# Selective scan, rotary cross-attention, and a top-two mixture of experts

A Trainium2 kernel in raw Bass, and a series of changes to it. Each change is traced through the code, then its result is given.

The kernel works through four chunks of 512 tokens. Its `mixer` half does the projections, the convolution and a selective scan over 16 states, and its `second` half does cross-attention and the expert layers. Each engine runs its own queue through the same `SCHEDULE`, with `second` one chunk behind `mixer`: chunk 0's mixer is peeled off in front, a `Fori` loop covers the middle, and the last `second` is peeled off at the end. The PSUM banks are split between the halves, and rings such as `bbc`, `we` and `cbc` carry rows and weights that SP loads. All order between engines comes from semaphores that are never reset: `Signal.at(j, k)` turns a chunk and a count within it into the threshold `j * self.per + k`.

## The inputs

The reference program's inputs, by name, type and shape:

~~~text
x: float32 [2, 1024, 256]
ctx_1024: float32 [2, 64, 256]
L0_attn_norm_w: float32 [256]
L0_attn_in_proj_w: float32 [1024, 256]
L0_attn_conv_w: float32 [512, 4]
L0_attn_conv_b: float32 [512]
L0_attn_x_proj_w: float32 [48, 512]
L0_attn_dt_proj_w: float32 [512, 16]
L0_attn_dt_proj_b: float32 [512]
L0_attn_A_log: float32 [512, 16]
L0_attn_D: float32 [512]
L0_attn_out_proj_w: float32 [256, 512]
L0_xattn_W_qa: float32 [8, 256, 256]
L0_xattn_b_qa: float32 [8, 256]
L0_xattn_W_ka: float32 [8, 256, 256]
L0_xattn_b_ka: float32 [8, 256]
L0_xattn_W_va: float32 [8, 256, 256]
L0_xattn_b_va: float32 [8, 256]
L0_xattn_W_qt: float32 [8, 256, 256]
L0_xattn_b_qt: float32 [8, 256]
L0_xattn_W_kt: float32 [8, 256, 256]
L0_xattn_b_kt: float32 [8, 256]
L0_xattn_W_vt: float32 [8, 256, 256]
L0_xattn_b_vt: float32 [8, 256]
L0_xattn_W_o: float32 [8, 256, 256]
L0_xattn_b_o: float32 [8, 256]
L0_xattn_W_ffn: float32 [8, 256, 256]
L0_xattn_b_ffn: float32 [8, 256]
L0_xattn_gamma: float32 [8, 256]
L0_xattn_beta: float32 [8, 256]
L0_xattn_gating_factor: float32 [8]
L0_ffn_gate_w: float32 [8, 256]
L0_ffn_w1: float32 [8, 256, 256]
L0_ffn_b1: float32 [8, 256]
L0_ffn_w2: float32 [8, 256, 256]
L0_ffn_b2: float32 [8, 256]
L0_ffn_w3: float32 [8, 256, 256]
L0_ffn_b3: float32 [8, 256]
L0_ffn_sw1: float32 [256, 256]
L0_ffn_sb1: float32 [256]
L0_ffn_sw2: float32 [256, 256]
L0_ffn_sb2: float32 [256]
L0_ffn_sw3: float32 [256, 256]
L0_ffn_sb3: float32 [256]
~~~

## The kernel

This version passes the check below. Parts that the changes do not touch are left out, as marked.

~~~python
from contextlib import ExitStack
import numpy as np
import concourse.bass as bass
from concourse import mybir
F32 = mybir.dt.float32
I32 = mybir.dt.int32
U32 = mybir.dt.uint32
ALU = mybir.AluOpType
ACT = mybir.ActivationFunctionType
AX = mybir.AxisListType
P = 128
SEQS, SEQ = 2, 1024
DM = 256
KD = DM // P
DI = 2 * DM
Q = DI // P
NS = 16
RANK = 16
TAPS = 4
TC = 512
NT = TC // P
CHUNKS = SEQS * SEQ // TC
CPS = SEQ // TC
HEADS, HD = 8, 32
HB = HEADS // 2
CTX = 64
KEYS = 2 * CTX
EXPERTS = 8
ALL = EXPERTS + 1
WRING, CRING = 2, 3
EPS = 1e-5
LINEAR = 30.0
VEC = {}
_at = 0
for _name, _n in (("norm_w", KD), ("conv_w", Q * TAPS), ("conv_b", Q), ("dt_b", Q), ("skip", Q), ("A_log", Q * NS),
                  ("bq", HB), ("bq_swap", HB), ("bk", HB), ("bk_swap", HB), ("gamma", KD), ("beta", KD),
                  ("b1", ALL * KD), ("b3", ALL * KD), ("gate", 1)):
    VEC[_name] = (_at, _at + _n)
    _at += _n
VECS = _at
T_X1T, T_Q, T_S, T_PT = 0, 1, 3, 4
T_O3, T_RES3, T_LNT, T_FFN, T_GATE, T_COMB, T_EXP = 11, 12, 13, 14, 15, 16, 17
T_OUT = T_EXP + 2 * ALL + 1
PRE_TICKS = 4
def schedule():
    steps = [("pre", 0), ("am", 0), ("pre", 1), ("am", 1), ("pre", 2), ("am", 2), ("pre", 3), ("am", 3)]
    t = PRE_TICKS
    for n in range(NS):
        for half in range(2):
            steps += [("scan", n, half), ("am", t)]
            t += 1
    steps.append(("scan_end",))
    steps.append(("post",))
    steps += [("am", k) for k in range(t, T_OUT + 1)]
    return steps
SCHEDULE = schedule()
class Signal:
    def __init__(self, sem, per):
        self.sem, self.per = sem, per
    def at(self, j, k):
        return self.sem, j * self.per + k
def is_first(j):
    return isinstance(j, int) and j == 0
def block_kernel(nc, x, w_in, w_out, w_xp, w_dt, w_q, w_qs, w_k, w_ks, w_v, w_o, w_f, w_gate, experts, b2, vecs, rows,
                 ctx_t, rope_q, rope_k, out):
    ctx = ExitStack()
    with ctx:
        def sb(name, shape, dt=F32):
            return ctx.enter_context(nc.sbuf_tensor(name, shape, dt))
        def signal(name, per):
            s = Signal(ctx.enter_context(nc.semaphore(name)), per)
            signals[name] = s
            return s
        signals = {}
        ps = ctx.enter_context(nc.psum_tensor("ps", [P, 8, 512], F32))
        win = sb("win", [P, KD, 2 * DI])
        wout = sb("wout", [P, Q, DM])
        wxp = sb("wxp", [P, Q, RANK + 2 * NS])
        wdt = sb("wdt", [RANK, DI])
        wq = sb("wq", [P, KD, 2 * DM])
        wqs = sb("wqs", [P, KD, 2 * DM])
        wo = sb("wo", [P, KD, DM])
        wf = sb("wf", [P, KD, DM])
        wgate = sb("wgate", [P, KD, EXPERTS])
        b2s = sb("b2s", [ALL, DM])
        vec = sb("vec", [P, VECS])
        row = sb("row", [1, 4, DM])
        kblk = sb("kblk", [P, SEQS, HB * 2 * KEYS])
        vx = sb("vx", [P, SEQS, HEADS * (HD + 1)])
        conv = sb("conv", [P, Q, TAPS, P])
        ident = sb("ident", [P, P])
        ones = sb("ones", [1, P])
        iota_i = sb("iota_i", [P, EXPERTS], I32)
        iota8 = sb("iota8", [P, EXPERTS])
        keep = sb("keep", [P, CHUNKS])
        power = sb("power", [P, NT])
        neg_a = sb("neg_a", [P, Q * NS])
        half_b1 = sb("half_b1", [P, ALL * KD])
        ratio = sb("ratio", [P, 4])
# ... lines 100 to 164 left out
        brow_dram = nc.dram_tensor("brow_dram", (NS, TC), F32, kind="Internal").ap()
        comb_dram = nc.dram_tensor("comb_dram", (ALL, TC), F32, kind="Internal").ap()
        def col(name, i=0, n=1):
            a = VEC[name][0] + i
            return vec[:, a:a + n]
        one = lambda name: signal(name, 0)
        w_setup, w_mix, w_att = one("w_setup"), one("w_mix"), one("w_att")
        consts, ident_set, zeroed, iota_set = one("consts"), one("ident_set"), one("zeroed"), one("iota_set")
        setup_act, setup_dve, setup_pe = one("setup_act"), one("setup_dve"), one("setup_pe")
        kv_done, conv_set = one("kv_done"), one("conv_set")
        x_in = signal("x_in", 16)
        sq_done = signal("sq_done", 1)
# ... lines 177 to 191 left out
        ctok_done = signal("ctok_done", 1)
        brow_out = signal("brow_out", 16)
        bbc_in = [signal(f"bbc_in{s}", 16 * NS // 4) for s in range(2)]
        dp_ps = signal("dp_ps", Q)
        ymin_done = signal("ymin_done", Q)
# ... lines 197 to 202 left out
        da_done = signal("da_done", NS * Q)
        dbu_done = signal("dbu_done", NS)
        scan_done = signal("scan_done", NS * Q)
        ht_ps = signal("ht_ps", NS * NT)
# ... lines 207 to 255 left out
        ab_ps = signal("ab_ps", 2 * ALL)
        th_done = signal("th_done", 2 * ALL)
        ga_done = signal("ga_done", 2 * ALL)
        gac_done = signal("gac_done", 2 * EXPERTS)
        gm_done = signal("gm_done", 2 * ALL)
        hh_done = signal("hh_done", 2 * ALL)
        o_ps = signal("o_ps", 2 * ALL)
        xo_done = signal("xo_done", NT)
        fin_done = signal("fin_done", NT)
        out_store = signal("out_store", 16)
        block = ctx.enter_context(nc.Block())
        def streams(eng, mixer, second):
            def body(i, first, last):
                for kind, *which in SCHEDULE:
                    if kind == "am":
                        if not first:
                            second(i - 1, which[0])
                    elif not last:
                        mixer(i, kind, *which)
            body(0, True, False)
            with eng.Fori(1, CHUNKS, 1) as i:
                body(i, False, False)
            body(CHUNKS, False, True)
        @block.sync
        def _(sp):
            for dst, src in ((ctxt, ctx_t), (wk, w_k), (wks, w_ks), (wv, w_v)):
                sp.dma_start(dst, src.rearrange("(k p) n -> p k n", p=P)).then_inc(w_setup.sem, 16)
            sp.dma_start(ropek, rope_k.rearrange("a p n -> p a n")).then_inc(w_setup.sem, 16)
            sp.dma_start(row[:, :, :].rearrange("o a n -> o (a n)"), rows).then_inc(w_setup.sem, 16)
            sp.dma_start(vec[:, :], vecs).then_inc(w_setup.sem, 16)
            sp.dma_start(win[:, :, :], w_in.rearrange("(k p) n -> p k n", p=P)).then_inc(w_mix.sem, 16)
            sp.dma_start(wxp[:, :, :], w_xp.rearrange("(k p) n -> p k n", p=P)).then_inc(w_mix.sem, 16)
            sp.dma_start(wdt[:, :], w_dt).then_inc(w_mix.sem, 16)
            sp.dma_start(wout[:, :, :], w_out.rearrange("(k p) n -> p k n", p=P)).then_inc(w_mix.sem, 16)
            for dst, src in ((wq, w_q), (wqs, w_qs), (wo, w_o), (wf, w_f), (wgate, w_gate)):
                sp.dma_start(dst[:, :, :], src.rearrange("(k p) n -> p k n", p=P)).then_inc(w_att.sem, 16)
            sp.dma_start(b2s[:, :], b2).then_inc(w_att.sem, 16)
            def load_bbc(j, pair):
                if pair >= 2:
                    sp.wait_ge(*dbu_done.at(j, 2 * pair - 2))
                sp.dma_start(bbc[:, pair % 2, :, :].rearrange("p a t -> p (a t)"),
                             brow_dram[2 * pair:2 * pair + 2, :].rearrange("a t -> (a t)").partition_broadcast(P)
                             ).then_inc(bbc_in[pair % 2].sem, 16)
            def mixer(j, kind, n=0, half=0):
                if kind == "pre" and n == 0:
                    sp.wait_ge(*res_done.at(j, 0))
                    sp.dma_start(xt[:, :, :], x[bass.ds(j, 1)].rearrange("a t p d -> p (a t) d")
                                 ).then_inc(x_in.sem, 16)
                if kind == "pre" and n == 3:
                    sp.wait_ge(*brow_done.at(j, 1))
                    sp.dma_start(brow_dram, brow).then_inc(brow_out.sem, 16)
                    sp.wait_ge(*brow_out.at(j, 16))
                    load_bbc(j, 0)
                    load_bbc(j, 1)
                if kind == "scan" and half == 1 and n % 2 == 1 and n // 2 + 2 < NS // 2:
                    load_bbc(j, n // 2 + 2)
            def load_expert(j, e):
                if e >= WRING:
                    sp.wait_ge(*o_ps.at(j, 2 * (e - WRING) + 2))
                else:
                    sp.wait_ge(*o_ps.at(j, 0))
                sp.dma_start(we[:, e % WRING, :, :].rearrange("p a n -> p (a n)"), experts[e]
                             ).then_inc(we_in[e % WRING].sem, 16)
            def load_comb(j, e):
                if e >= CRING:
                    sp.wait_ge(*gac_done.at(j, 2 * (e - CRING) + 2))
                sp.dma_start(cbc[:, e % CRING, :], comb_dram[e, :].partition_broadcast(P)
                             ).then_inc(cbc_in[e % CRING].sem, 16)
            def second(j, t):
                if t == 0:
                    sp.wait_ge(*rot_done.at(j, 0))
                    sp.dma_start(rope[:, :, :], rope_q[bass.ds(j, 1)].rearrange("c a p t -> p (c a) t")
                                 ).then_inc(rope_in.sem, 16)
                if t == T_LNT:
                    for e in range(WRING):
                        load_expert(j, e)
                if t == T_COMB:
                    sp.wait_ge(*combt_done.at(j, 1))
                    sp.dma_start(comb_dram, combt[0:ALL, :]).then_inc(comb_out.sem, 16)
                    sp.wait_ge(*comb_out.at(j, 16))
                    for e in range(CRING):
                        load_comb(j, e)
                for e in range(ALL):
                    if t == T_EXP + 2 * e + 2:
                        if e + WRING < ALL:
                            load_expert(j, e + WRING)
                        if e + CRING < EXPERTS:
                            load_comb(j, e + CRING)
                if t == T_OUT:
                    sp.wait_ge(*fin_done.at(j, NT))
                    sp.dma_start(out[bass.ds(j, 1)].rearrange("a t p d -> p (a t) d"), xa[:, :, :]
                                 ).then_inc(out_store.sem, 16)
            streams(sp, mixer, second)
            sp.wait_ge(*out_store.at(CHUNKS, 0))
        @block.gpsimd
        def _(pool):
            pool.memset(ident[:, :], 0.0).then_inc(zeroed.sem, 1)
            pool.memset(ones[:, :], 1.0).then_inc(consts.sem, 1)
            pool.memset(power[:, :], -0.5).then_inc(consts.sem, 1)
            for c in range(CHUNKS):
                pool.memset(keep[:, c:c + 1], 0.0 if c % CPS == 0 else 1.0).then_inc(consts.sem, 1)
            pool.memset(kblk[:, :, :], 0.0).then_inc(consts.sem, 1)
            pool.memset(vx[:, :, :], 1.0).then_inc(consts.sem, 1)
            pool.memset(carry[:, :, :], 0.0).then_inc(consts.sem, 1)
            pool.memset(hist[:, :, :], 0.0).then_inc(consts.sem, 1)
            pool.memset(comb[:, :, :], 1.0).then_inc(consts.sem, 1)
            pool.iota(iota_i[:, :], pattern=[[1, EXPERTS]], base=0, channel_multiplier=0).then_inc(iota_set.sem, 1)
            pool.wait_ge(zeroed.sem, 1)
            pool.affine_select(out=ident[:, :], in_=ident[:, :], compare_op=ALU.not_equal, fill=1.0,
                               base=0, pattern=[[-1, P]], channel_multiplier=1).then_inc(ident_set.sem, 1)
            def mixer(j, kind, n=0, half=0):
                if kind == "pre" and n == 0:
                    pool.wait_ge(*ms_done.at(j, 1))
                    if is_first(j):
                        pool.wait_ge(consts.sem, 7 + CHUNKS)
                    pool.tensor_tensor(rms[:, :], ms[:, :], power[:, :], ALU.pow).then_inc(rms_done.sem, 1)
                if kind == "scan" and half == 0:
                    pool.wait_ge(*bbc_in[n // 2 % 2].at(j, 16 * (n // 4 + 1)))
                    pool.wait_ge(*v_done.at(j, Q))
                    pool.wait_ge(*scan_done.at(j, max(0, Q * (n - 1))))
                    pool.tensor_tensor(dbu[:, n % 2, :, :], v[:, :, :],
                                       bbc[:, n // 2 % 2, n % 2, :].rearrange("p (o t) -> p o t", o=1)
                                       .to_broadcast([P, Q, TC]), ALU.mult).then_inc(dbu_done.sem, 1)
                if kind == "post":
                    rstd_of(j, "x1")
            def rstd_of(j, k):
                pool.wait_ge(*norm[k]["ve"].at(j, 1))
                pool.tensor_tensor(rstd[k][:, :], ve[k][:, :], power[:, :], ALU.pow
                                   ).then_inc(norm[k]["rstd"].sem, 1)
            def second(j, t):
                if t in (T_Q, T_Q + 1):
                    for b in range(2 * (t - T_Q), 2 * (t - T_Q) + 2):
                        pool.wait_ge(*rot_done.at(j, 2 * b + 2))
                        pool.tensor_tensor(qr[:, b, :], qr[:, b, :], qtmp[:, b % 2, :], ALU.add
                                           ).then_inc(q_done.sem, 1)
                if t == T_RES3:
                    rstd_of(j, "xl")
                if t == T_FFN:
                    rstd_of(j, "x2")
                e, ib = divmod(t - T_EXP, 2)
                if 0 <= e < EXPERTS:
                    pool.wait_ge(*ga_done.at(j, 2 * e + ib + 1))
                    pool.wait_ge(*cbc_in[e % CRING].at(j, 16 * (e // CRING + 1)))
                    pool.wait_ge(*gm_done.at(j, max(0, 2 * e + ib - 1)))
                    pool.tensor_tensor(gac[:, ib, :], ga[:, ib, :], cbc[:, e % CRING, :], ALU.mult
                                       ).then_inc(gac_done.sem, 1)
                if t == T_OUT:
                    rstd_of(j, "xo")
            streams(pool, mixer, second)
        @block.scalar
        def _(act):
            act.preload_act_table(ACT.Exp)
# ... lines 408 to 410 left out
            def mixer(j, kind, n=0, half=0):
                if kind == "pre" and n == 0:
                    act.wait_ge(*x_in.at(j, 16))
                    act.wait_ge(*out_ps.at(j, 0))
                    for t in range(NT):
                        last = act.activation(xn[:, t, :], xt[:, t, :], ACT.Square, accum_out=ssq[:, t:t + 1])
                    last.then_inc(sq_done.sem, 1)
                if kind == "pre" and n == 1:
                    for k in range(KD):
                        act.wait_ge(*xnt_ps.at(j, k + 1))
                        act.activation(xnt[:, k, :], ps[:, k, :], ACT.Copy, scale=col("norm_w", k)
                                       ).then_inc(xnt_done.sem, 1)
                    for q in range(Q):
                        act.wait_ge(*xz_ps.at(j, Q + q + 1))
                        act.activation(sz[:, q, :], ps[:, (2 + q) % 4, :], ACT.Silu).then_inc(sz_done.sem, 1)
                if kind == "pre" and n == 2:
                    for q in range(Q):
                        act.wait_ge(*conv_ps.at(j, q + 1))
                        act.activation(u[:, q, :], ps[:, (2 + q) % 4, :], ACT.Silu, bias=col("conv_b", q)
                                       ).then_inc(u_done.sem, 1)
                    act.wait_ge(*xp_ps.at(j, 1))
                    act.activation(dtr, ps[0:RANK, 2, :], ACT.Copy).then_inc(dtr_done.sem, 1)
                    act.wait_ge(*xp_ps.at(j, 2))
                    act.wait_ge(*brow_out.at(j, 0))
                    act.activation(brow, ps[32:32 + NS, 3, :], ACT.Copy).then_inc(brow_done.sem, 1)
                if kind == "pre" and n == 3:
                    for q in range(Q):
                        act.wait_ge(*ymin_done.at(j, q + 1))
                        act.activation(delta[:, q, :], delta[:, q, :], ACT.Exp).then_inc(exp_done.sem, 1)
                    for q in range(Q):
                        act.wait_ge(*exp_done.at(j, q + 1))
                        act.activation(delta[:, q, :], delta[:, q, :], ACT.Ln, bias=1.0).then_inc(ln_done.sem, 1)
                if kind == "scan":
                    for q in range(2 * half, 2 * half + 2):
                        unit = n * Q + q
                        act.wait_ge(*delta_done.at(j, Q))
                        act.wait_ge(*scan_done.at(j, max(0, unit - 1)))
                        act.activation(ps[:, unit % 2, :], delta[:, q, :], ACT.Exp,
                                       scale=neg_a[:, q * NS + n:q * NS + n + 1]).then_inc(da_done.sem, 1)
                    if half == 1 and n >= 1:
                        save_carry(j, n - 1)
                if kind == "scan_end":
                    save_carry(j, NS - 1)
            def save_carry(j, n):
                act.wait_ge(*scan_done.at(j, Q * (n + 1)))
                act.activation(carry[:, n, :], hs[:, n % 2, :, TC - 1], ACT.Copy).then_inc(carry_done.sem, 1)
            def second(j, t):
                if t == T_X1T:
                    for k in range(KD):
                        act.wait_ge(*x1t_ps.at(j, k + 1))
                        act.activation(x1t[:, k, :], ps[:, 4 + k, :], ACT.Copy).then_inc(x1t_done.sem, 1)
                for tile in range(NT):
                    if t == T_S + 2 * tile:
                        if tile:
                            out_rows(j, tile - 1)
                        act.wait_ge(*sub_done.at(j, tile + 1))
                        act.activation(prob, prob, ACT.Exp, scale=HD ** -0.5).then_inc(p_done.sem, 1)
                    if t == T_PT + 2 * tile:
                        act.wait_ge(*pt_ps.at(j, tile + 1))
                        act.activation(probt.rearrange("p (a n) -> p a n", a=2), ps[:, 6:8, :], ACT.Copy
                                       ).then_inc(pt_done.sem, 1)
                if t == T_O3:
                    out_rows(j, NT - 1)
                if t == T_LNT:
                    for k in range(KD):
                        act.wait_ge(*xlt_ps.at(j, k + 1))
                        act.activation(x1t[:, k, :], ps[:, 4 + k, :], ACT.Identity, scale=col("gamma", k),
                                       bias=col("beta", k)).then_inc(xlt_done.sem, 1)
                if t == T_GATE:
                    for k in range(KD):
                        act.wait_ge(*x2t_ps.at(j, k + 1))
                        act.activation(x2t[:, k, :], ps[:, 4 + k, :], ACT.Copy).then_inc(x2t_done.sem, 1)
                    act.wait_ge(*ls_done.at(j, 1))
                    act.activation(el[:, :, :], ls[:, :, :], ACT.Exp).then_inc(el_done.sem, 1)
                if t == T_COMB:
                    act.wait_ge(*combt_ps.at(j, 1))
                    act.wait_ge(*comb_out.at(j, 0))
                    act.activation(combt[:, :], ps[0:ALL, 4, :], ACT.Copy).then_inc(combt_done.sem, 1)
                e, ib = divmod(t - T_EXP, 2)
                if 0 <= e < ALL:
                    c = 2 * e + ib
                    bias = half_b1[:, c:c + 1]
                    act.wait_ge(*ab_ps.at(j, c + 1))
                    act.wait_ge(*gm_done.at(j, max(0, c - 1)))
                    act.activation(ga[:, ib, :], ps[:, 4, :], ACT.Identity, scale=0.5, bias=bias
                                   ).then_inc(ga_done.sem, 1)
                    act.activation(th[:, ib, :], ps[:, 4, :], ACT.Tanh, scale=0.5, bias=bias
                                   ).then_inc(th_done.sem, 1)
            def out_rows(j, tile):
                act.wait_ge(*ont_ps.at(j, tile + 1))
                act.activation(ont[:, :, :], ps[:, 6, 0:DM].rearrange("p (k n) -> p k n", k=KD), ACT.Copy
                               ).then_inc(ont_done.sem, 1)
            streams(act, mixer, second)
        @block.tensor
        def _(pe):
            pe.wait_ge(w_setup.sem, 7 * 16)
            for s, w in enumerate((wk, wks)):
                for b in range(HB):
                    for k in range(KD):
                        last = pe.matmul(ps[:, 4 + s, b * P:(b + 1) * P], w[:, k, b * P:(b + 1) * P], ctxt[:, k, :],
                                         start=(k == 0), stop=(k == KD - 1))
            last.then_inc(setup_pe.sem, 1)
            pe.wait_ge(consts.sem, 7 + CHUNKS)
            for s in range(SEQS):
                for a in range(2):
                    o = ps[a * CTX:(a + 1) * CTX, 6, s * DM:(s + 1) * DM]
                    for k in range(KD):
                        pe.matmul(o, ctxt[:, k, s * CTX:(s + 1) * CTX], wv[:, k, a * DM:(a + 1) * DM],
                                  start=(k == 0), stop=False)
                    last = pe.matmul(o, ones[0:1, 0:CTX], row[0:1, a, :], start=False, stop=True)
            last.then_inc(setup_pe.sem, 1)
            def transposes(bank, src, tiles, sig):
                for t in range(tiles):
                    last = pe.transpose(ps[:, bank, t * P:(t + 1) * P], src(t), ident[:, :])
                last.then_inc(sig.sem, 1)
            def mixer(j, kind, n=0, half=0):
                if kind == "pre" and n == 1:
                    if is_first(j):
                        pe.wait_ge(ident_set.sem, 1)
                        pe.wait_ge(w_mix.sem, 4 * 16)
                        pe.wait_ge(conv_set.sem, 1)
                    pe.wait_ge(*xn_done.at(j, 1))
                    pe.wait_ge(*res_done.at(j, 0))
                    for k in range(KD):
                        transposes(k, lambda t: xn[:, t, k * P:(k + 1) * P], NT, xnt_ps)
                    pe.wait_ge(*xnt_done.at(j, KD))
                    for m in range(2 * Q):
                        if m >= Q:
                            pe.wait_ge(*xi_done.at(j, m - Q + 1))
                        for k in range(KD):
                            last = pe.matmul(ps[:, (2 + m) % 4, :], win[:, k, m * P:(m + 1) * P], xnt[:, k, :],
                                             start=(k == 0), stop=(k == KD - 1))
                        last.then_inc(xz_ps.sem, 1)
                if kind == "pre" and n == 2:
                    pe.wait_ge(*hist_in.at(j, 1))
                    for q in range(Q):
                        pe.wait_ge(*sz_done.at(j, q + 1))
                        for k in range(TAPS):
                            last = pe.matmul(ps[:, (2 + q) % 4, :], conv[:, q, k, :], xi[:, q, k:k + TC],
                                             start=(k == 0), stop=(k == TAPS - 1))
                        last.then_inc(conv_ps.sem, 1)
                    pe.wait_ge(*u_done.at(j, Q))
                    for s in range(2):
                        for q in range(Q):
                            last = pe.matmul(ps[32 * s:32 * s + NS, 2 + s, :], wxp[:, q, s * NS:(s + 1) * NS], u[:, q, :],
                                             start=(q == 0), stop=(q == Q - 1))
                        last.then_inc(xp_ps.sem, 1)
                    for t in range(NT):
                        for q in range(Q):
                            last = pe.matmul(ps[:, 0, t * NS:(t + 1) * NS], u[:, q, t * P:(t + 1) * P],
                                             wxp[:, q, 2 * NS:3 * NS], start=(q == 0), stop=(q == Q - 1))
                    last.then_inc(xp_ps.sem, 1)
                if kind == "pre" and n == 3:
                    pe.wait_ge(*dtr_done.at(j, 1))
                    pe.wait_ge(*brow_done.at(j, 1))
                    pe.wait_ge(*ctok_done.at(j, 1))
                    for q in range(Q):
                        pe.matmul(ps[:, (1 + q) % 4, :], wdt[:, q * P:(q + 1) * P], dtr,
                                  start=True, stop=True).then_inc(dp_ps.sem, 1)
                if kind == "scan" and n >= 1:
                    state_rows(j, n - 1, half)
                if kind == "scan_end":
                    state_rows(j, NS - 1, 0)
                    state_rows(j, NS - 1, 1)
                if kind == "post":
                    if is_first(j):
                        pe.wait_ge(w_att.sem, 6 * 16)
                        pe.wait_ge(kv_done.sem, 2)
                    pe.wait_ge(*y_done.at(j, NS * NT))
                    for q in range(Q):
                        transposes(q, lambda t: yacc[:, t, q * P:(q + 1) * P], NT, yt_ps)
                    pe.wait_ge(*yg_done.at(j, Q))
                    for t in range(NT):
                        for q in range(Q):
                            last = pe.matmul(ps[:, t // 2, t % 2 * DM:(t % 2 + 1) * DM], v[:, q, t * P:(t + 1) * P],
                                             wout[:, q, :], start=(q == 0), stop=(q == Q - 1))
                        last.then_inc(out_ps.sem, 1)
            def state_rows(j, n, half):
                for t in range(2 * half, 2 * half + 2):
                    pe.wait_ge(*scan_done.at(j, Q * (n + 1)))
                    pe.wait_ge(*y_done.at(j, max(0, n * NT + t - 1)))
                    transposes(2 + t % 2, lambda q: hs[:, n % 2, q, t * P:(t + 1) * P], Q, ht_ps)
            def second(j, t):
                if t == T_X1T:
                    pe.wait_ge(*x1_done.at(j, NT))
                    pe.wait_ge(*xo_done.at(j, 0))
                    pe.wait_ge(*hh_done.at(j, 0))
                    for k in range(KD):
                        transposes(4 + k, lambda t: x1[:, t, k * P:(k + 1) * P], NT, x1t_ps)
                if t in (T_Q, T_Q + 1):
                    pe.wait_ge(*x1t_done.at(j, KD))
                    for b in range(2 * (t - T_Q), 2 * (t - T_Q) + 2):
                        for s, w in enumerate((wq, wqs)):
                            o = 2 * b + s
                            if o >= 4:
                                pe.wait_ge(*rot_done.at(j, o - 3))
                            for k in range(KD):
                                last = pe.matmul(ps[:, 4 + (2 + o) % 4, :], w[:, k, b * P:(b + 1) * P], x1t[:, k, :],
                                                 start=(k == 0), stop=(k == KD - 1))
                            last.then_inc(q_ps.sem, 1)
                for tile in range(NT):
                    if t == T_S + 2 * tile:
                        pe.wait_ge(*q_done.at(j, HB))
                        pe.wait_ge(*rot_done.at(j, 2 * HB))
                        if tile:
                            pe.wait_ge(*on_done.at(j, tile))
                            pe.wait_ge(*xa_done.at(j, tile - 1))
                        for b in range(HB):
                            last = pe.matmul(ps[:, 4 + b // 2, b % 2 * 2 * KEYS:(b % 2 + 1) * 2 * KEYS],
                                             qr[:, b, tile * P:(tile + 1) * P],
                                             kblk[:, bass.ds(j // CPS, 1), b * 2 * KEYS:(b + 1) * 2 * KEYS]
                                             .rearrange("p a n -> p (a n)"), start=True, stop=True)
                        last.then_inc(s_ps.sem, 1)
                        if tile:
                            turn_out(j, tile - 1)
                    if t == T_PT + 2 * tile:
                        if tile:
                            out_proj(j, tile - 1)
                        pe.wait_ge(*p_done.at(j, tile + 1))
                        for h in range(HEADS):
                            last = pe.transpose(ps[:, 6 + h // 4, h % 4 * P:(h % 4 + 1) * P],
                                                prob[:, h * KEYS:(h + 1) * KEYS], ident[:, :])
                        last.then_inc(pt_ps.sem, 1)
                        pe.wait_ge(*pt_done.at(j, tile + 1))
                        for h in range(HEADS):
                            c = slice(h * (HD + 1), (h + 1) * (HD + 1))
                            last = pe.matmul(ps[:, 4, c], probt[:, h * P:(h + 1) * P],
                                             vx[:, bass.ds(j // CPS, 1), c].rearrange("p a n -> p (a n)"),
                                             start=True, stop=True)
# ... lines 640 to 698 left out
            def out_cols(tile):
                return ps[:, 6 + tile // 2, tile % 2 * DM:(tile % 2 + 1) * DM]
            def turn_out(j, tile):
                pe.wait_ge(*on_done.at(j, tile + 1))
                transposes(6, lambda k: on[:, k * P:(k + 1) * P], KD, ont_ps)
            def out_proj(j, tile):
                pe.wait_ge(*ont_done.at(j, tile + 1))
                pe.wait_ge(*sub_done.at(j, min(tile + 2, NT)))
                for k in range(KD):
                    pe.matmul(ps[:, 5, 0:DM], ont[:, k, :], wo[:, k, :], start=(k == 0), stop=False)
                pe.matmul(ps[:, 5, 0:DM], ones[0:1, :], row[0:1, 2, :], start=False, stop=True
                          ).then_inc(ao_ps.sem, 1)
            streams(pe, mixer, second)
        @block.vector
        def _(dve):
# ... lines 714 to 737 left out
            for s in range(SEQS):
                for g in range(4):
# ... lines 740 to 742 left out
                    if g % 2:
                        last = dve.tensor_scalar(o, i, ratio[r, 2:3], None, ALU.mult)
                    else:
                        last = dve.tensor_copy(o, i)
            last.then_inc(kv_done.sem, 1)
            dve.wait_ge(setup_pe.sem, 2)
            for s in range(SEQS):
                last = dve.tensor_copy(vx[:, s, :].rearrange("p (h d) -> p h d", h=HEADS)[:, :, 0:HD],
                                       ps[:, 6, s * DM:(s + 1) * DM].rearrange("p (h d) -> p h d", h=HEADS))
            last.then_inc(kv_done.sem, 1)
            def mixer(j, kind, n=0, half=0):
                if kind == "pre" and n == 0:
# ... lines 755 to 790 left out
                if kind == "scan" and half == 0:
                    for q in range(Q):
# ... lines 793 to 796 left out
                        dve.wait_ge(*da_done.at(j, unit + 1))
                        dve.wait_ge(*dbu_done.at(j, n + 1))
                        if n >= 2:
                            dve.wait_ge(*ht_ps.at(j, (n - 1) * NT))
# ... lines 801 to 807 left out
                if kind == "post":
                    for q in range(Q):
                        dve.wait_ge(*yt_ps.at(j, q + 1))
                        dve.wait_ge(*dbu_done.at(j, NS))
                        dve.scalar_tensor_tensor(out=v[:, q, :], in0=u[:, q, :], scalar=col("skip", q),
                                                 in1=ps[:, q, :], op0=ALU.mult, op1=ALU.add).then_inc(yd_done.sem, 1)
# ... lines 814 to 822 left out
            def sum_states(j, n):
                for t in range(NT):
                    c = ctok[:, t, n:n + 1]
                    dve.wait_ge(*ht_ps.at(j, n * NT + t + 1))
                    if n == 0:
                        dve.wait_ge(*ctok_done.at(j, 1))
                        dve.wait_ge(*xz_ps.at(j, 2 * Q))
                        dve.tensor_scalar(yacc[:, t, :], ps[:, 2 + t % 2, :], c, None, ALU.mult).then_inc(y_done.sem, 1)
                    else:
                        dve.wait_ge(*y_done.at(j, (n - 1) * NT + t + 1))
                        dve.scalar_tensor_tensor(out=yacc[:, t, :], in0=ps[:, 2 + t % 2, :], scalar=c,
                                                 in1=yacc[:, t, :], op0=ALU.mult, op1=ALU.add).then_inc(y_done.sem, 1)
# ... lines 835 to 853 left out
            def residual(j, tile):
                dve.wait_ge(*ao_ps.at(j, tile + 1))
                if tile == 0:
                    dve.wait_ge(*out_store.at(j, 0))
                dve.tensor_tensor(xa[:, tile, :], ps[:, 5, 0:DM], x1[:, tile, :], ALU.add).then_inc(xa_done.sem, 1)
            def second(j, t):
                if t in (T_Q, T_Q + 1):
                    for b in range(2 * (t - T_Q), 2 * (t - T_Q) + 2):
                        for s, bias in enumerate(("bq", "bq_swap")):
# ... lines 863 to 867 left out
                            if s == 1:
                                dve.wait_ge(*q_done.at(j, max(0, b - 1)))
                            dve.scalar_tensor_tensor(out=(qtmp[:, b % 2, :] if s else qr[:, b, :]),
                                                     in0=ps[:, 4 + (2 + o) % 4, :], scalar=col(bias, b),
                                                     in1=rope[:, s, :], op0=ALU.add, op1=ALU.mult
# ... lines 873 to 909 left out
                if 0 <= e < ALL:
                    c = 2 * e + ib
                    dve.wait_ge(*th_done.at(j, c + 1))
                    if e < EXPERTS:
                        dve.wait_ge(*gac_done.at(j, c + 1))
                    else:
                        dve.wait_ge(*ga_done.at(j, c + 1))
                    dve.wait_ge(*hh_done.at(j, max(0, c - 1)))
                    dve.scalar_tensor_tensor(out=gm[:, ib, :], in0=th[:, ib, :], scalar=1.0,
                                             in1=(gac if e < EXPERTS else ga)[:, ib, :],
                                             op0=ALU.add, op1=ALU.mult).then_inc(gm_done.sem, 1)
                    dve.wait_ge(*gm_done.at(j, c + 1))
# ... lines 922 to 965 left out
            streams(dve, mixer, second)
        return signals
def _swap(a):
    return a.reshape(*a.shape[:-1], -1, 2)[..., ::-1].reshape(a.shape)
def _pairs(a, t):
    n = a.shape[0]
    return np.concatenate([a.reshape(n, HEADS, HD), t.reshape(n, HEADS, HD)], axis=2).reshape(n, 2 * DM)
def _rope_tables(positions):
    inv = (1.0 / 10000.0 ** (np.arange(0, HD, 2, dtype=np.float32) / np.float32(HD))).astype(np.float32)
    freqs = positions.astype(np.float32)[:, None] * inv[None, :]
    emb = np.concatenate([freqs, freqs], axis=-1).T
    sign = np.where(np.arange(HD) % 2 == 0, -1.0, 1.0).astype(np.float32)[:, None]
    cos, sin = np.cos(emb).astype(np.float32), (np.sin(emb) * sign).astype(np.float32)
    return np.stack([np.tile(cos, (P // HD, 1)), np.tile(sin, (P // HD, 1))])
def _layout(I):
    A = {k: np.asarray(v) for k, v in I.items()}
# ... lines 982 to 1001 left out
    arrays = {
# ... lines 1003 to 1012 left out
        "rope_k": _rope_tables(np.tile(np.arange(CTX), SEQS)),
    }
    return {k: np.ascontiguousarray(v) for k, v in arrays.items()}
def kernel(**inputs):
    import concourse.bacc as bacc
    from concourse.bass_utils import run_bass_kernel_spmd
    nc = bacc.Bacc("TRN2", target_bir_lowering=False, num_devices=1)
    arrays = _layout(inputs)
    args = [nc.dram_tensor(f"in_{n}", a.shape, mybir.dt.from_np(a.dtype), kind="ExternalInput").ap()
            for n, a in arrays.items()]
    out = nc.dram_tensor("out", (CHUNKS, NT, P, DM), F32, kind="ExternalOutput").ap()
    block_kernel(nc, *args, out)
    r = run_bass_kernel_spmd(nc, [{f"in_{n}": a for n, a in arrays.items()}], core_ids=[0])
    return r.results[0]["out"].reshape(SEQS, SEQ, DM)
~~~

## The check

Each version is built for the chip and then run in the instruction-level simulator with its race detector on. The run must end, and the outputs must be finite and agree with the reference within bounds. A version can fail by a data race (a PSUM bank conflict among them), a semaphore race, a deadlock, NaN or inf, wrong values, a read of memory that it has not written, or a refusal by the build. The simulator fills memory that was never written with NaN and refuses most reads of bytes that still belong to an earlier tile.

## Change 1, to the kernel above

~~~diff
--- before.py
+++ after.py
@@ -291,8 +291,11 @@
                 sp.dma_start(dst[:, :, :], src.rearrange("(k p) n -> p k n", p=P)).then_inc(w_att.sem, 16)
             sp.dma_start(b2s[:, :], b2).then_inc(w_att.sem, 16)
             def load_bbc(j, pair):
+                sp.wait_ge(*brow_out.at(j, 16))
                 if pair >= 2:
                     sp.wait_ge(*dbu_done.at(j, 2 * pair - 2))
+                else:
+                    sp.wait_ge(*dbu_done.at(j, 0))
                 sp.dma_start(bbc[:, pair % 2, :, :].rearrange("p a t -> p (a t)"),
                              brow_dram[2 * pair:2 * pair + 2, :].rearrange("a t -> (a t)").partition_broadcast(P)
                              ).then_inc(bbc_in[pair % 2].sem, 16)
@@ -303,8 +306,9 @@
                                  ).then_inc(x_in.sem, 16)
                 if kind == "pre" and n == 3:
                     sp.wait_ge(*brow_done.at(j, 1))
+                    for s in range(2):
+                        sp.wait_ge(*bbc_in[s].at(j, 0))
                     sp.dma_start(brow_dram, brow).then_inc(brow_out.sem, 16)
-                    sp.wait_ge(*brow_out.at(j, 16))
                     load_bbc(j, 0)
                     load_bbc(j, 1)
                 if kind == "scan" and half == 1 and n % 2 == 1 and n // 2 + 2 < NS // 2:
@@ -319,6 +323,8 @@
             def load_comb(j, e):
                 if e >= CRING:
                     sp.wait_ge(*gac_done.at(j, 2 * (e - CRING) + 2))
+                else:
+                    sp.wait_ge(*gac_done.at(j, 0))
                 sp.dma_start(cbc[:, e % CRING, :], comb_dram[e, :].partition_broadcast(P)
                              ).then_inc(cbc_in[e % CRING].sem, 16)
             def second(j, t):
~~~

The change adds waits on SP to `load_bbc`, `load_comb` and the step that stores `brow`, and moves the `brow_out` wait into `load_bbc`. Two things are to be checked: whether every added threshold is reached by work that does not itself wait on a later SP instruction, and whether each load from `brow_dram` still follows the full completion of that chunk's store into it.

In chunk 0 the thresholds with `k` of 0 are 0. For later j, SP reaches `dbu_done.at(j, 0)`, 16·j, past `brow_done.at(j, 1)`. ACT posts that after chunk j-1's `scan_end`, where `save_carry` waits for `scan_done` of 64·j, and DVE's scan steps wait `dbu_done.at(j, n + 1)` up to 16. `bbc_in[s].at(j, 0)` is 64·j: pairs 0 to 7 give each slot four loads of 16, all issued earlier on SP. `gac_done.at(j, 0)` is 16·j. SP has passed `combt_done.at(j, 1)`, which ACT posts after waiting for `gm_done` of 16 in chunk j-1, and DVE's step c = 15 there waited for 16 of `gac_done`. No threshold needs a later SP instruction.

One store a chunk writes `brow_dram` and adds 16. `load_bbc` asks for 16·j + 16, and earlier chunks supply only 16·j, so all 16 must arrive. The Trainium skill, "DMA: Bandwidth & Descriptors", says only the full 16 means the data landed. The store itself waits until both slots' earlier loads have finished reading.

Verdict: it passes the check.

Result: the version passed the check.

## Change 2, to the kernel above

~~~diff
--- before.py
+++ after.py
@@ -58,7 +58,7 @@
     def __init__(self, sem, per):
         self.sem, self.per = sem, per
     def at(self, j, k):
-        return self.sem, j * self.per + k
+        return self.sem, j * self.per + k + 1
 def is_first(j):
     return isinstance(j, int) and j == 0
 def block_kernel(nc, x, w_in, w_out, w_xp, w_dt, w_q, w_qs, w_k, w_ks, w_v, w_o, w_f, w_gate, experts, b2, vecs, rows,
@@ -349,6 +349,9 @@
             sp.wait_ge(*out_store.at(CHUNKS, 0))
         @block.gpsimd
         def _(pool):
+            for s in signals.values():
+                if s.per:
+                    pool.sem_inc(s.sem, 1)
             pool.memset(ident[:, :], 0.0).then_inc(zeroed.sem, 1)
             pool.memset(ones[:, :], 1.0).then_inc(consts.sem, 1)
             pool.memset(power[:, :], -0.5).then_inc(consts.sem, 1)
~~~

The change raises every threshold returned by `Signal.at` by one and has the Pool queue add one to each semaphore with a nonzero `per` at its start. Two things are to be checked: whether every semaphore waited on through `at` receives exactly one such extra increment, and whether semaphores also incremented by DMAs or other engines take `pool.sem_inc` without a race or a stuck wait.

`signals[name] = s` records every object that `signal` makes, before `nc.Block()` is entered, and Pool's loop visits each entry once. Objects from `one` have `per` of 0 and are skipped. The printed waits on them use bare numbers, such as `w_mix.sem, 4 * 16`, and never `at`. Every other object gets one increment for the whole run, and `at` adds one to the absolute threshold, not one per chunk. So `x_in.at(j, 16)` asks for 16·j + 17, and j + 1 loads plus Pool's one make exactly that.

Increments add up in any order, and the waits are at-least waits. For an old threshold T the new one is T + 1: with Pool's increment present it needs T real ones, without it T + 1, never fewer than T. A DMA wait of 17 therefore still needs all 16 shares. The loop heads Pool's queue, before any Pool wait, so it depends on no engine. SP's `res_done.at(0, 0)`, now 1, opens on it alone, and `out_store.at(CHUNKS, 0)`, now 65, meets 64 + 1.

Verdict: it passes the check.

Result: the version passed the check.

## Change 3, on top of change 2

~~~diff
--- before.py
+++ after.py
@@ -58,7 +58,7 @@
     def __init__(self, sem, per):
         self.sem, self.per = sem, per
     def at(self, j, k):
-        return self.sem, j * self.per + k + 1
+        return self.sem, j * self.per + k
 def is_first(j):
     return isinstance(j, int) and j == 0
 def block_kernel(nc, x, w_in, w_out, w_xp, w_dt, w_q, w_qs, w_k, w_ks, w_v, w_o, w_f, w_gate, experts, b2, vecs, rows,
~~~

The change returns `Signal.at` to `j * self.per + k` while the `pool.sem_inc` loop at the start of the Pool queue stays. Two things are to be checked: whether a wait such as `xnt_done.at(j, KD)` still implies that all the producer's counted instructions have finished, and whether a wait such as `x_in.at(j, 16)` still implies that the whole DMA has landed.

In chunk 0 `xnt_done.at(j, KD)` is 2, and ACT adds one per copy. With Pool's increment the count is 2 after the first copy, so PE may read `xnt[:, 1, :]` before it is written. This place is broken.

The x load adds 16 to `x_in`, and ACT waits for 16. Fifteen shares and Pool's one satisfy it, so part of `xt` may be missing. This place is broken too.

Both still need something from another queue. Pool's first chunk step does not. It waits `ms_done.at(j, 1)`, which is 1 in chunk 0, and Pool's own loop has already posted that. `consts` reaches 7 + CHUNKS = 11 from Pool's own memsets. Then `pool.tensor_tensor(rms[:, :], ms[:, :], power[:, :], ALU.pow)` runs. No Pool line writes `ms`, nor do the printed "pre" 0 steps of SP and ACT, and PE has none, which leaves DVE. DVE's steps start behind `setup_pe` of 2, which PE posts after seven loads and its setup matmuls. Nothing holds Pool for them, so it reads `ms` unwritten.

Verdict: it reads memory that it has not written, or goes out of bounds.

Result: the version read memory that it had not written, or went out of bounds.

~~~text
RuntimeError: Attempt to read data for sbuf tensor ms (id: 44) accessed memory that's uninitialized
~~~

## Change 4, to the kernel above

This one passes the check and is taken as given; a later change starts from it.

~~~diff
--- before.py
+++ after.py
@@ -598,6 +598,8 @@
                     for k in range(KD):
                         transposes(4 + k, lambda t: x1[:, t, k * P:(k + 1) * P], NT, x1t_ps)
                 if t in (T_Q, T_Q + 1):
+                    if j is 0:
+                        pe.wait_ge(w_att.sem, 6 * 16)
                     pe.wait_ge(*x1t_done.at(j, KD))
                     for b in range(2 * (t - T_Q), 2 * (t - T_Q) + 2):
                         for s, w in enumerate((wq, wqs)):
~~~

## Change 5, on top of change 4

This one passes the check and is taken as given; later changes start from it.

~~~diff
--- before.py
+++ after.py
@@ -366,7 +366,7 @@
             def mixer(j, kind, n=0, half=0):
                 if kind == "pre" and n == 0:
                     pool.wait_ge(*ms_done.at(j, 1))
-                    if is_first(j):
+                    if j is 0:
                         pool.wait_ge(consts.sem, 7 + CHUNKS)
                     pool.tensor_tensor(rms[:, :], ms[:, :], power[:, :], ALU.pow).then_inc(rms_done.sem, 1)
                 if kind == "scan" and half == 0:
@@ -598,8 +598,6 @@
                     for k in range(KD):
                         transposes(4 + k, lambda t: x1[:, t, k * P:(k + 1) * P], NT, x1t_ps)
                 if t in (T_Q, T_Q + 1):
-                    if j is 0:
-                        pe.wait_ge(w_att.sem, 6 * 16)
                     pe.wait_ge(*x1t_done.at(j, KD))
                     for b in range(2 * (t - T_Q), 2 * (t - T_Q) + 2):
                         for s, w in enumerate((wq, wqs)):
~~~

## Change 6, on top of change 5

~~~diff
--- before.py
+++ after.py
@@ -291,8 +291,11 @@
                 sp.dma_start(dst[:, :, :], src.rearrange("(k p) n -> p k n", p=P)).then_inc(w_att.sem, 16)
             sp.dma_start(b2s[:, :], b2).then_inc(w_att.sem, 16)
             def load_bbc(j, pair):
+                sp.wait_ge(*brow_out.at(j, 16))
                 if pair >= 2:
                     sp.wait_ge(*dbu_done.at(j, 2 * pair - 2))
+                else:
+                    sp.wait_ge(*dbu_done.at(j, 0))
                 sp.dma_start(bbc[:, pair % 2, :, :].rearrange("p a t -> p (a t)"),
                              brow_dram[2 * pair:2 * pair + 2, :].rearrange("a t -> (a t)").partition_broadcast(P)
                              ).then_inc(bbc_in[pair % 2].sem, 16)
@@ -366,7 +369,7 @@
             def mixer(j, kind, n=0, half=0):
                 if kind == "pre" and n == 0:
                     pool.wait_ge(*ms_done.at(j, 1))
-                    if j is 0:
+                    if is_first(j):
                         pool.wait_ge(consts.sem, 7 + CHUNKS)
                     pool.tensor_tensor(rms[:, :], ms[:, :], power[:, :], ALU.pow).then_inc(rms_done.sem, 1)
                 if kind == "scan" and half == 0:
@@ -525,7 +528,7 @@
                 last.then_inc(sig.sem, 1)
             def mixer(j, kind, n=0, half=0):
                 if kind == "pre" and n == 1:
-                    if is_first(j):
+                    if j is 0:
                         pe.wait_ge(ident_set.sem, 1)
                         pe.wait_ge(w_mix.sem, 4 * 16)
                         pe.wait_ge(conv_set.sem, 1)
@@ -573,9 +576,6 @@
                     state_rows(j, NS - 1, 0)
                     state_rows(j, NS - 1, 1)
                 if kind == "post":
-                    if is_first(j):
-                        pe.wait_ge(w_att.sem, 6 * 16)
-                        pe.wait_ge(kv_done.sem, 2)
                     pe.wait_ge(*y_done.at(j, NS * NT))
                     for q in range(Q):
                         transposes(q, lambda t: yacc[:, t, q * P:(q + 1) * P], NT, yt_ps)
@@ -598,6 +598,8 @@
                     for k in range(KD):
                         transposes(4 + k, lambda t: x1[:, t, k * P:(k + 1) * P], NT, x1t_ps)
                 if t in (T_Q, T_Q + 1):
+                    if j is 0:
+                        pe.wait_ge(w_att.sem, 6 * 16)
                     pe.wait_ge(*x1t_done.at(j, KD))
                     for b in range(2 * (t - T_Q), 2 * (t - T_Q) + 2):
                         for s, w in enumerate((wq, wqs)):
~~~

The change adds waits to `load_bbc`, swaps the first-chunk tests in Pool's and PE's `mixer`, removes PE's `w_att` and `kv_done` waits from "post", and puts a `w_att` wait under `j is 0` in `second`. Two things are to be checked: whether PE's reads of `kblk` and `vx` follow DVE's setup writes, and whether PE's first reads of `wq` and `wqs` follow their loads.

DVE's setup copies fill `kblk` and `vx` and post `kv_done` before `streams(dve, mixer, second)`. PE's "post" loses its `kv_done` wait but keeps `y_done.at(j, NS * NT)`, 64 in chunk 0, all posted by DVE's `sum_states`. The Trainium skill, "TensorE: Matmul & The Clock Gate", calls VectorE's queue strict FIFO, so those 64 stand behind the copies, and PE reads `kblk` and `vx` later still. This place holds.

Six loads raise `w_att` to 96. In the version it starts from, PE waited for them in "post". The wait now sits in `second` under `j is 0`. `streams` calls `second(i - 1, which[0])` with the loop's value for chunks 0 to 2 and with the integer 3 at the end. Neither is the integer 0, so the wait is never emitted.

PE's matmuls on `wq` and `wqs` then follow no wait on `w_att`. They come a whole mixer chunk later. The fault is the semaphore's: the program ends with no engine ordered after all the increments of `w_att`.

Verdict: it fails with a semaphore race.

Result: the version failed with a semaphore race.

~~~text
SemaphoreRace: The program ends on core 0 but no engine of the core is ordered after these semaphore increments. Wait for each on core 0 before the program ends (a plain Pool drain also waits for Pool's own DMAs):
  semaphore $102 w_att: SP (I-68) (incremented it to 96)
~~~
